# A change to a kernel

A Trainium2 kernel in raw Bass. Each change is traced through the code before it is run; then its result is given, and at the end why.

## The inputs

From the reference program:

~~~python
kernel_name = 'mk_decoder_preln_d2_seqx_r8_989d7f'
~~~

The reference program's inputs, by name, type and shape:

~~~text
x: float32 [64, 64, 128]
ctx_1024: float32 [64, 64, 128]
L0_attn_Wq: float32 [128, 128]
L0_attn_Wk: float32 [128, 128]
L0_attn_Wv: float32 [128, 128]
L0_attn_Wbeta: float32 [128, 4]
L0_attn_Wo: float32 [128, 128]
L0_attn_g_norm: float32 [32]
L0_xattn_Wq: float32 [128, 128]
L0_xattn_Wk: float32 [128, 128]
L0_xattn_Wv: float32 [128, 128]
L0_xattn_Wo: float32 [128, 128]
L0_ffn_Wqkv: float32 [6, 128, 3072]
L0_ffn_q_scale: float32 [6, 64]
L0_ffn_k_scale: float32 [6, 64]
L0_ffn_Wo: float32 [6, 1024, 128]
L0_ffn_ln_g: float32 [6, 128]
L0_ffn_ln_b: float32 [6, 128]
L0_ffn_W1: float32 [6, 128, 682]
L0_ffn_b1: float32 [6, 682]
L0_ffn_W2: float32 [6, 341, 128]
L0_ffn_b2: float32 [6, 128]
L1_attn_Wq: float32 [128, 128]
L1_attn_bq: float32 [128]
L1_attn_Wk: float32 [128, 128]
L1_attn_bk: float32 [128]
L1_attn_Wv: float32 [128, 128]
L1_attn_bv: float32 [128]
L1_attn_Wo: float32 [128, 128]
L1_attn_bo: float32 [128]
L1_xattn_Wi_w: float32 [8, 384]
L1_xattn_Wi_b: float32 [8]
L1_xattn_Wf_w: float32 [8, 384]
L1_xattn_Wf_b: float32 [8]
L1_xattn_gn_w: float32 [128]
L1_xattn_gn_b: float32 [128]
L1_ffn_gate: float32 [128, 16]
L1_ffn_W1: float32 [16, 128, 256]
L1_ffn_b1: float32 [16, 256]
L1_ffn_W2: float32 [16, 256, 128]
L1_ffn_b2: float32 [16, 128]
~~~

## The kernel

This version passes the check below. Parts that the changes do not touch are left out, as marked.

~~~python
from contextlib import ExitStack
import numpy as np
import concourse.bass as bass
from concourse import mybir
F32 = mybir.dt.float32
U32 = mybir.dt.uint32
BF = mybir.dt.bfloat16
ALU = mybir.AluOpType
ACT = mybir.ActivationFunctionType
AX = mybir.AxisListType.X
NT = 32
DEPTH = 6
DI = 341
BLK = [(0, 128), (128, 128), (256, 85)]
NEG = -2.0 ** 100
def shape_constants():
    c = {}
    i = np.arange(128)
    b, s = i // 64, i % 64
    same = b[:, None] == b[None, :]
    c["ident"] = np.eye(128)
    sh = np.zeros((128, 128))
# ... lines 23 to 34 left out
    c["id32"] = np.tile(np.eye(32), (4, 1))
# ... lines 36 to 53 left out
    c["rotc"] = np.tile(np.concatenate([cq, ck], 1), (2, 1))
    c["rots"] = np.tile(np.concatenate([sq, sk], 1), (2, 1))
# ... lines 56 to 59 left out
    c["iota"] = np.tile(np.arange(16.0), (128, 1))
    return {k: np.ascontiguousarray(v, dtype=np.float32) for k, v in c.items()}
MARKS = {}
ENG = ("pe", "act", "dve", "pool")
AB_ORDER = {
# ... lines 65 to 70 left out
DE_ORDER = {
# ... lines 72 to 87 left out
EXPERTS = "ABCDEFGHIJKLMNOP"
C_ORDER = {
# ... lines 90 to 97 left out
NORM = ("d1", "d2", "d3", "d", "d4")
# ... lines 99 to 106 left out
SLOT = {"ab": 12.999, "c": 11.246, "de": 24.357}
BEGIN = {
# ... lines 109 to 112 left out
EMPTIED = {
# ... lines 114 to 120 left out
AB_EMPTIED = {
# ... lines 122 to 127 left out
AB_PAIRS = ("G", "s", "u")
DE_EMPTIED = {
# ... lines 130 to 136 left out
DE_PAIRS = ("s", "G", "u")
class Unit:
    def __init__(self, kind, stage, ring, base, **at):
        self.kind, self.stage, self.ring = kind, stage, ring
        self.base = dict(base)
        self.marks = MARKS[kind + "f" if at.get("last") or at.get("l") == 0 and kind == "C1" else kind]
        self.count = dict.fromkeys(ENG, 0)
        self.at = at
        for e in ENG:
            base[e] += len(self.marks[e])
    def on(self, e, mark):
        return f"{self.stage}_{e}{self.ring}", self.base[e] + self.marks[e].index(mark) + 1
    def name(self, e, mark, sems):
        assert self.marks[e][self.count[e]] == mark, (self.kind, e, mark, self.marks[e][self.count[e]])
        self.count[e] += 1
        return sems[f"{self.stage}_{e}{self.ring}"]
# ... lines 153 to 155 left out
    def __init__(self, eng, sems):
        self.eng, self.sems, self.got = eng, sems, {}
    def wait_ge(self, name, value):
        if self.got.get(name, 0) < value:
            self.eng.wait_ge(self.sems[name], value)
            self.got[name] = value
def ring_units(kinds, stage, rings):
    base = [dict.fromkeys(ENG, 0) for _ in range(rings)]
    out, before = [], [None] * rings
    for n, k in enumerate(kinds):
        if k is None:
            out.append(None)
            continue
        u = Unit(k[0], stage, n % rings, base[n % rings], **k[1])
        u.prev = before[n % rings]
        before[n % rings] = u
        out.append(u)
    return out
def build(nc, din, out, stages=("A", "B", "C", "D", "E", "F"), depth=DEPTH):
    with ExitStack() as ctx:
        def sb(name, shape, dt=F32):
            return ctx.enter_context(nc.sbuf_tensor(name, shape, dt))
        PS = [ctx.enter_context(nc.psum_tensor(f"ps{p}", [128, 1024], F32)) for p in range(4)]
        bank = [PS[i // 2][:, 512 * (i % 2):512 * (i % 2) + 512] for i in range(8)]
# ... lines 180 to 182 left out
        OF = 8192
        O1, O2, OQS = OF, OF + 682, OF + 1066
        WB = sb("WB", [128, OF + 1066 + 128])
        SETS = {
            "a": ("ident", "WA", "lev", "id32", "upd64", "WoA", "gA"),
            "b": ("XWq", "XWk", "XWv", "XWo", "causm", "hm8"),
            "c": ("shift", "bandm", "rotc", "rots", "lng", "lnb", "b1"),
            "d": ("upd", "id64", "hm16", "half", "caus01", "iota", "D_W", "D_b", "D_Wo", "D_bo", "E_W", "E_b", "E_gw", "E_gb", "F_gate", "F_b1", "F_b2"),
        }
        T = {n: sb("t_" + n, list(din[n].shape)) for names in SETS.values() for n in names}
        ident = T["ident"]
        halfn = sb("halfn", [128, 8])
        woA = sb("woA", [128, 128])
        rc = sb("rc", [128, 2, 2, 64])
        rs = sb("rs", [128, 2, 2, 64])
        XS = sb("XS", [128, 4, 128])
        BIG = sb("BIG", [128, 25600])
        BUF = [BIG[:, 6400 * p:6400 * p + 6400] for p in range(4)]
# ... lines 201 to 209 left out
        def bc_mid(ap, n):
            return ap.unsqueeze(1).broadcast_to([ap.shape[0], n, ap.shape[1]])
        def bc(ap, n):
            return ap.unsqueeze(2).broadcast_to([ap.shape[0], ap.shape[1], n])
        def g64(ap):
            return ap.rearrange("p (g j) -> p g j", j=64)
        def v64(ap):
            return ap.rearrange("p (h d) -> p h d", d=64)
        def h3(ap):
            return ap.rearrange("p (h d) -> p h d", d=32)
        AB = ring_units([("AB", dict(t=t)) for t in range(NT)] if "A" in stages else [], "ab", 8)
# ... lines 221 to 229 left out
        CC = ring_units(kinds, "c", 12)
        uC1 = {(u.at["l"], u.at["t"]): u for u in CC if u and u.kind == "C1"}
        uC2 = {(u.at["l"], u.at["g"]): u for u in CC if u and u.kind == "C2"}
        DE = ring_units([("DE", dict(t=t)) for t in range(NT)] if "D" in stages else [], "de", 8)
        last1, last2 = uC1.get((depth - 1, NT - 1)), uC2.get((depth - 1, 7))
        def unit(seq, n):
            return seq[n] if 0 <= n < len(seq) else None
        def x_in(t):
            return f"x{t // 4}", 16
        def c1_x(t, stage):
            got = x_in(t)
            if AB:
                got = AB[t].on("dve", "y")
            if "C" < stage and uC2:
                got = uC2[(depth - 1, t // 4)].on("dve", "x")
            if "D" < stage and DE:
                got = DE[t].on("dve", "xP")
            return got
        def after_one(u):
            return [AB[29 + 2 * u.at["t"]].on("pe", "w")] if AB and u.at["l"] == 0 and u.at["t"] < 2 else []
        def after_two(u):
            if not AB or u.at["l"] or u.at["t"] > 2:
                return []
            return [[AB[31].on("pe", "w"), AB[30].on("pe", "y")], [AB[30].on("pe", "y"), AB[31].on("pe", "y")], [AB[31].on("pe", "y")]][u.at["t"]]
# ... lines 254 to 256 left out
        sems = {n: ctx.enter_context(nc.semaphore("s_" + n)) for n in names}
        block = ctx.enter_context(nc.Block())
        def qkv_free(l):
            return [uC1[(l, NT - 1)].on("pe", "o")]
        def ab_bufs(u):
            b, t = Tiles(), u.at["t"]
            one = BIG[:, 3200 * (t % 4):3200 * (t % 4) + 3200]
            two = BIG[:, 12800 + 3712 * (t % 3):16512 + 3712 * (t % 3)]
            b.xnA, b.xA, b.SQ, b.QKB, b.R = one[:, 0:128], one[:, 128:256], one[:, 256:512], one[:, 512:896], one[:, 896:1024]
            b.TT, b.QM, b.AT, b.CX, b.BT = one[:, 1024:1408], one[:, 1408:1664], one[:, 1664:1792], one[:, 1792:1920], one[:, 1920:2432]
            b.E, b.D, b.X, b.Z, b.W = (one[:, 2432 + 128 * i:2560 + 128 * i] for i in range(5))
            b.ON, b.oT = b.xnA, b.xA
            b.xnB, b.xc, b.On, b.OT = two[:, 0:128], two[:, 128:384], two[:, 3456:3584], two[:, 3584:3712]
            b.k4, b.qT = two[:, 384:896], two[:, 896:1024]
            b.P, b.PT = ([two[:, 1408 + 1024 * n + 512 * i:1920 + 1024 * n + 512 * i] for i in range(2)] for n in range(2))
            b.V9, b.sm, b.st, b.mv = V9[t % 4], sm_[t % 8], st_[t % 8], mv_[t % 8]
            return b
        def before(u, k):
            n = NT * u.at["l"] + u.at["t"] - k
            return uC1[(n // NT, n % NT)] if n >= 0 else None
        def c_bufs(u, h):
            b, n = Tiles(), 2 * (NT * u.at["l"] + u.at["t"]) + int(h)
            one = BIG[:, 2560 * (n % 4):2560 * (n % 4) + 2560]
            two = BIG[:, 10240 + 2048 * (n % 6):12288 + 2048 * (n % 6)]
            b.T1, b.T2, b.sq = one[:, 0:1024], one[:, 1024:2048], one[:, 2048:2560]
            b.qT, b.kT, b.VV, b.P = (two[:, 512 * i:512 * i + 512] for i in range(4))
            b.PT, b.OT = b.qT, b.kT
            return b
        def c_OT(u):
            n = 2 * (NT * u.at["l"] + u.at["t"]) % 6
            two = BIG[:, 10240 + 2048 * n:14336 + 2048 * n].rearrange("p (f c) -> p f c", f=2)
            return two[:, :, 512:1024].rearrange("p f (g c) -> p f g c", c=128)
        def c_xT(u):
            c = 25088 + 128 * (u.at["t"] % 4)
            return BIG[:, c:c + 128]
        def c2_bufs():
            b, buf = Tiles(), BIG[:, 22528:25088]
            b.xn, b.xT, b.hT = buf[:, 0:512], buf[:, 512:1024], buf[:, 1024:2560]
            return b
        def de_bufs(u):
# ... lines 297 to 300 left out
            b.xn1, b.xT1, b.qk, b.sq, b.qn = one[:, 0:128], one[:, 128:256], one[:, 256:512], one[:, 512:768], one[:, 768:1024]
            b.k4, b.qT, b.On, b.oT = one[:, 1024:1536], one[:, 1536:1664], one[:, 3712:3840], one[:, 3840:3968]
            b.P, b.PT = ([one[:, 1664 + 1024 * n + 512 * i:2176 + 1024 * n + 512 * i] for i in range(2)] for n in range(2))
            b.xn2, b.xc, b.k2 = two[:, 0:128], two[:, 128:384], two[:, 384:640]
# ... lines 305 to 310 left out
        def schedule(e):
            due = []
            for seq, order, stage in ((AB, AB_ORDER, "ab"), (CC, C_ORDER, "c"), (DE, DE_ORDER, "de")):
                items = [(o[:-1], int(o[-1])) for o in order[e].split()]
                for n in range(len(seq) + 10):
                    for j, (ph, lag) in enumerate(items):
                        u = unit(seq, n - lag)
                        if u and stage == "c" and (u.kind[1] != ph[0] or ph[1:] in NORM and u.at["l"]):
                            continue
                        if u:
                            due.append((BEGIN[stage][e] + SLOT[stage] * (n + j / len(items)), u, ph[1:] if stage == "c" else ph))
            return [d[1:] for d in sorted(due, key=lambda d: d[0])]
# ... lines 323 to 326 left out
        def take(u, ph, marks, wide, banks):
            nonlocal turn
            turn += turn % wide
            u.bank[ph], u.after[ph] = turn % banks, ()
            for i in range(wide):
                u.after[ph] += full[(turn + i) % banks]
                full[(turn + i) % banks] = tuple((u, *m.split()) for m in marks)
            turn += wide
# ... lines 335 to 356 left out
        AB_READS = {"R": "J", "Q": "J", "q": "D", "d1": "b1", "d2": "b2", "d3": "b3", "d4": "b4", "U": "V", "N": "O", "w": "w",
                    "s0": "s", "s1": "s", "r": "u", "n": "u", "y": "y"}
        def twin(u, rows):
            return PS[u.bank["G"] // 2][rows, :].rearrange("p (k c) -> p k c", k=2)[:, :, 0:256].rearrange("p k (h c) -> p k h c", h=2)
        DE_READS = {"a": "J", "v": "J", "c0": "s", "c1": "s", "r": "u", "n": "u", "w": "w", "ge": "g", "cs": "cs", "md": "om",
# ... lines 362 to 364 left out
        def pair(u, c):
            return PS[u.bank["G"] // 2][:, :].rearrange("p (n c) -> p n c", n=2)[:, :, c:c + 256].rearrange("p n (g j) -> p n g j", j=64)
        def weighted(u):
            return PS[u.bank["u"] // 2][:, :].rearrange("p (n c) -> p n c", n=2)[:, :, 0:72].rearrange("p n (h d) -> p n h d", d=9)
        def program(ab, c1, c2, de, name):
            for u, ph in schedule(name):
                {"AB": ab, "C1": c1, "C2": c2, "DE": de}[u.kind](u, ph)
# ... lines 372 to 376 left out
            def consts(s):
                for n in SETS[s]:
                    eng.dma_start(T[n][:, :], din[n]).then_inc(sems["k_" + s], 16)
# ... lines 380 to 388 left out
            def attn_weights(l):
                b = 4096 * (l % 2)
                eng.dma_start(WB[:, b:b + 3072], din["Wqkv"][l]).then_inc(sems[f"wat{l % 2}"], 16)
                eng.dma_start(WB[:, b + 3072:b + 4096].rearrange("p (g n) -> p g n", g=8),
                              din["Wo"][l].rearrange("(g p) n -> p g n", p=128)).then_inc(sems[f"wat{l % 2}"], 16)
                if l:
                    w.wait_ge("rope", 6 * l)
                eng.dma_start(WB[:, OQS:OQS + 128], din["qs"][l]).then_inc(sems["wq"], 16)
            def ffn_weights(l):
                eng.dma_start(WB[:, O1:O1 + 682], din["W1"][l]).then_inc(sems["wf"], 16)
                eng.dma_start(WB[85:86, O2 + 256:O2 + 384], din["b2r"][l]).then_inc(sems["wf"], 16)
                for i, (r0, n) in enumerate(BLK):
                    eng.dma_start(WB[0:n, O2 + 128 * i:O2 + 128 * i + 128], din["W2"][l, r0:r0 + n, :]).then_inc(sems["wf"], 16)
            def shift(l, g):
                for i in range(4):
                    w.wait_ge(*uC1[(l, 4 * g + i)].on("dve", "o"))
                if g or l:
                    w.wait_ge(*uC2[(l, g - 1) if g else (l - 1, 7)].on("dve", "tr"))
                for r in (0, 64):
                    eng.dma_start(XS[r + 1:r + 64, :, 64:128], y_sb[r:r + 63, 4 * g:4 * g + 4, 64:128]).then_inc(sems["shift"], 16)
            def context(i):
                w.wait_ge(*uC2[(depth - 1, i)].on("dve", "x"))
                eng.dma_start(c_sb[:, 4 * i:4 * i + 4, :], cv[:, 4 * i:4 * i + 4, :]).then_inc(sems[f"c{i}"], 16)
            def expert_weights_1():
                eng.dma_start(WB[:, 0:4096].rearrange("p (e h) -> p e h", e=16),
                              din["F_W1"].rearrange("e d h -> d e h")).then_inc(sems["wm1"], 16)
            def expert_weights_2():
                for i in range(8):
                    eng.dma_start(WB[:, 4096 + 512 * i:4608 + 512 * i].rearrange("p (e k d) -> p e k d", e=2, k=2),
                                  din["F_W2"][2 * i:2 * i + 2].rearrange("e (k p) d -> p e k d", p=128)).then_inc(sems["wm2"], 16)
# ... lines 419 to 458 left out
        def _(te):
            w = Waits(te, sems)
            def mm(o, l, r, start=True, stop=True, check=True):
                return te.matmul(o, l, r, start=start, stop=stop, skip_group_check=not check)
            def tr(o, i):
                n = i.shape[0]
                return te.transpose(o, i, ident[0:n, 0:n])
            def blocks16(dst, lhs, rhs):
                for h in range(4):
                    c = slice(32 * h, 32 * h + 32)
                    for q in range(4):
                        r = slice(32 * q, 32 * q + 32)
                        o = mm(dst[r, c], lhs[r, c], rhs[r, c])
                return o
            def pe_ab(u, ph):
# ... lines 474 to 476 left out
                K = bank[u.bank.get(ph, 0)]
# ... lines 478 to 489 left out
                elif ph in ("G", "D"):
# ... lines 491 to 493 left out
                    qb, kT = b.TT[:, 0:256].rearrange("p (j c) -> p j c", j=2), b.TT[:, 256:384]
                    at = [(K2[h // 2], slice(32 * h, 32 * h + 32), 64 * ((h + half) % 2), 128 * (h % 2)) for h in range(4)]
                    for k, r, q, c in at:
                        mm(k[q:q + 64, c:c + 128].rearrange("p (j c) -> p j c", j=2), kT[r, q:q + 64], qb[r, :, q:q + 64])
                    for k, r, q, c in at:
                        o = mm(k[q + 32:q + 64, c + 64:c + 96], kT[r, q + 32:q + 64], qb[r, 1, q + 32:q + 64])
                elif ph[0] == "a":
                    n = int(ph[1])
                    w.wait_ge(*u.on("dve", f"t{n - 1}"))
                    w.wait_ge(*u.on("pool", "l"))
                    o = blocks16(K, b.BT[:, 128 * n - 128:128 * n], b.D)
                elif ph[0] == "b":
                    w.wait_ge(*u.on("act", "a" + ph[1]))
                    o = blocks16(K, b.E, b.X) if ph[1] < "4" else blocks16(K, b.X, b.E)
                elif ph == "Z":
                    w.wait_ge(*u.on("dve", "R"))
                    w.wait_ge(*u.on("dve", "d4"))
                    o = blocks16(K, b.E, b.R)
                elif ph == "W":
                    w.wait_ge(*u.on("act", "C"))
                    w.wait_ge(*u.on("act", "Z"))
                    for h in range(4):
                        c = slice(32 * h, 32 * h + 32)
                        for q in (0, 64):
                            o = mm(K[q + 32:q + 64, c], b.CX[q:q + 32, c], b.Z[q:q + 32, c])
                elif ph == "V":
                    w.wait_ge(*u.on("act", "W"))
                    for h in range(4):
                        c = slice(32 * h, 32 * h + 32)
                        for r in (slice(32, 64), slice(96, 128)):
                            o = mm(K[r, c], b.E[r, c], b.W[r, c])
                elif ph == "O":
                    w.wait_ge(*u.on("dve", "q"))
                    w.wait_ge(*u.on("dve", "U"))
                    for h in range(4):
                        c = slice(32 * h, 32 * h + 32)
                        for q in (slice(0, 64), slice(64, 128)):
                            o = mm(K[q, c], b.QM[q, 64 * h:64 * h + 64], b.Z[q, c])
                elif ph == "o":
                    w.wait_ge(*u.on("dve", "N"))
                    o = tr(K[:, 0:128], b.ON)
                elif ph == "w":
                    w.wait_ge(*u.on("act", "o"))
                    w.wait_ge("const", 3)
                    o = mm(K[:, 0:128], b.oT, woA[:, :])
                elif ph == "x":
                    w.wait_ge(f"c{t // 4}", 16)
                    tr(K[:, 128:256], c_sb[:, t, :])
                    w.wait_ge(*u.on("dve", "xn2"))
                    o = tr(K[:, 0:128], b.xnB)
                elif ph == "v":
                    w.wait_ge("k_b", 16 * len(SETS["b"]))
                    w.wait_ge(*u.on("act", "x"))
                    o = mm(K[:, 0:128], b.xc[:, 128:256], T["XWv"][:, :])
                elif ph == "q":
                    w.wait_ge("k_b", 16 * len(SETS["b"]))
                    w.wait_ge(*u.on("act", "x"))
                    mm(K[:, 0:128], T["XWq"][:, :], b.xc[:, 0:128])
                    o = mm(K[:, 128:256], T["XWk"][:, :], b.xc[:, 128:256])
                elif ph == "s":
                    w.wait_ge(*u.on("act", "q"))
                    o = scores(u.bank[ph], b.qT, b.k4, 512)
                elif ph[0] == "p":
                    w.wait_ge(*u.on("act", "e" + ph[1]))
                    for i in range(4):
                        o = tr(K[:, 128 * i:128 * i + 128], b.P[int(ph[1])][:, 128 * i:128 * i + 128])
                elif ph == "u":
                    for m in ("v", "p0", "p1"):
                        w.wait_ge(*u.on("act", m))
                    o = weighted16(u.bank[ph], b.PT, b.V9)
                elif ph == "t":
                    w.wait_ge(*u.on("dve", "n"))
                    o = tr(K[:, 0:128], b.On)
                elif ph == "y":
                    w.wait_ge(*u.on("act", "t"))
                    o = mm(K[:, 0:128], b.OT, T["XWo"][:, :])
                o.then_inc(u.name("pe", ph, sems), 1)
            def scores(k, qT, km, n):
                def half(a, bb):
                    return a[:, 0:n].rearrange("p (i b c) -> p i b c", b=2, c=64)[:, :, bb, :]
                for bb in range(2):
                    for g in range(4):
                        r, par = slice(32 * g, 32 * g + 32), 64 * (g % 2)
                        o = mm(half(bank[k + g // 2][par:par + 64, :], bb), qT[r, 64 * bb:64 * bb + 64], half(km[r, :], bb))
                return o
            def weighted16(k, PT, V):
                for j in range(8):
                    c = 128 * (j % 4) + 64 * (j // 4)
                    for n in range(2):
                        for bb in range(2):
                            q, r, v = slice(64 * bb, 64 * bb + 64), slice(64 * (bb ^ n), 64 * (bb ^ n) + 64), 72 * n + 9 * j
                            o = mm(bank[k + n][r, 9 * j:9 * j + 9], PT[n][q, c:c + 64], V[q, v:v + 9])
                return o
            def pe_bank(u, ph):
                for v, e, m in u.after[ph]:
                    w.wait_ge(*v.on(e, m))
                return bank[u.bank[ph]] if ph in u.bank else None
            def half(hf, par):
                return slice(64 * (par ^ hf), 64 * (par ^ hf) + 64)
            def prime(h):
                w.wait_ge("k_a", 16 * len(SETS["a"]))
                for v, e, m in primed[h]:
                    w.wait_ge(*v.on(e, m))
                for i in range(4):
                    o = mm(bank[6 + h][:, 128 * i:128 * i + 128], ident[:, :], ident[:, :], start=(i == 0), stop=(i == 3))
                o.then_inc(sems["prime"], 1)
            def pe_c1(u, ph):
                l, t, h = u.at["l"], u.at["t"], ph[-1]
                K, b = pe_bank(u, ph), c_bufs(u, int(h) if h in "01" else 0)
                if ph == "x":
                    w.wait_ge("const", 3)
                    if l + t == 0:
                        prime(0)
                        prime(1)
                    if l == 0:
                        w.wait_ge(*u.on("dve", "d4"))
                    else:
                        w.wait_ge(*uC2[(l - 1, t // 4)].on("dve", "o"))
                    tr(K[:, 0:128], y_sb[:, t, :]).then_inc(u.name("pe", ph, sems), 1)
                elif ph[0] in "qkv":
                    w.wait_ge(f"wat{l % 2}", 32 * (l // 2 + 1))
                    w.wait_ge(*u.on("act", "x"))
                    c = 4096 * (l % 2) + 1024 * "qkv".index(ph[0]) + 512 * int(h)
                    mm(K, c_xT(u), WB[:, c:c + 512]).then_inc(u.name("pe", ph, sems), 1)
                elif ph[0] in "ab":
                    w.wait_ge(*u.on("pool", "n" + h))
                    for i in range(4):
                        c = 512 * (ph[0] == "b") + 128 * i
                        o = tr(K[:, 128 * i:128 * i + 128], b.T1[:, c:c + 128])
                    o.then_inc(u.name("pe", ph, sems), 1)
                elif ph == "s":
                    for m in ("a0", "b0", "f0", "a1", "b1", "f1"):
                        w.wait_ge(*u.on("act", m))
                    for i in range(8):
                        for hf in range(2):
                            b, K = c_bufs(u, hf), bank[u.bank[f"s{hf}"]]
                            for par in range(2):
                                c, r = slice(64 * i, 64 * i + 64), slice(64 * par, 64 * par + 64)
                                o = mm(K[half(hf, par), c], b.qT[r, c], b.kT[r, c], start=False, stop=i == 7, check=False)
                    o.then_inc(u.name("pe", ph, sems), 1)
                elif ph[0] == "p":
                    w.wait_ge(*u.on("pool", "p" + h))
                    for i in range(4):
                        o = tr(K[:, 128 * i:128 * i + 128], b.P[:, 128 * i:128 * i + 128])
                    o.then_inc(u.name("pe", ph, sems), 1)
                elif ph == "y":
                    for m in ("p0", "v0", "p1", "v1"):
                        w.wait_ge(*u.on("act", m))
                    for hf in range(2):
                        b = c_bufs(u, hf)
                        for i in range(8):
                            hp, par = i // 2, i % 2
                            c, r = 256 * hf + 64 * hp, 128 * hp + half(hf, par).start
                            for bb in range(2):
                                q = slice(64 * bb, 64 * bb + 64)
                                o = mm(bank[u.bank[f"y{bb}"]][64 * par:64 * par + 64, c:c + 64],
                                       b.VV[q, 64 * i:64 * i + 64], b.PT[q, r:r + 64])
                    o.then_inc(u.name("pe", ph, sems), 1)
                elif ph == "o":
                    w.wait_ge(*u.on("act", "o0"))
                    w.wait_ge(*u.on("act", "o1"))
                    for hf in range(2):
                        b = c_bufs(u, hf)
                        for i in range(4):
                            c = 4096 * (l % 2) + 3072 + 512 * hf + 128 * i
                            o = mm(K[:, 0:128], b.OT[:, 128 * i:128 * i + 128], WB[:, c:c + 128], start=(hf + i == 0), stop=(hf + i == 4))
                    o.then_inc(u.name("pe", ph, sems), 1)
            def pe_c2(u, ph):
                l, g = u.at["l"], u.at["g"]
                K, b = pe_bank(u, ph), c2_bufs()
                if ph == "tr":
                    w.wait_ge(*u.on("dve", "tr"))
                    for i in range(4):
                        o = tr(K[:, 128 * i:128 * i + 128], b.xn[:, 128 * i:128 * i + 128])
                    o.then_inc(u.name("pe", ph, sems), 1)
                elif ph[0] in "ga":
                    r0, m = BLK[int(ph[1])]
                    w.wait_ge("wf", 80 * (l + 1))
                    w.wait_ge(*u.on("act", "tr"))
                    c = O1 + r0 + (DI if ph[0] == "g" else 0)
                    mm(K[0:m, :], WB[:, c:c + m], b.xT).then_inc(u.name("pe", ph, sems), 1)
                elif ph == "o":
                    for n in range(3):
                        w.wait_ge(*u.on("dve", f"a{n}"))
                    for i in range(4):
                        for n, (r0, m) in enumerate(BLK):
                            m += n == 2
                            o = mm(K[:, 128 * i:128 * i + 128], b.hT[0:m, 512 * n + 128 * i:512 * n + 128 * i + 128],
                                   WB[0:m, O2 + 128 * n:O2 + 128 * n + 128], start=(n == 0), stop=(n == 2))
                    o.then_inc(u.name("pe", ph, sems), 1)
            def pe_de(u, ph):
                t, b = u.at["t"], de_bufs(u)
                for v, e, m in u.after[ph]:
                    w.wait_ge(*v.on(e, m))
                K = bank[u.bank[ph]]
                if ph == "X1":
                    w.wait_ge("k_d", 16 * len(SETS["d"]))
                    w.wait_ge(*u.on("dve", "xn1"))
                    o = tr(K[:, 0:128], b.xn1)
                elif ph == "J":
                    w.wait_ge(*u.on("act", "X1"))
                    o = mm(K[:, 0:384], b.xT1, T["D_W"][:, :])
                elif ph == "T":
                    w.wait_ge(*u.on("dve", "qn"))
                    tr(K[:, 0:128], b.qn[:, 0:128])
                    o = tr(K[:, 128:256], b.qn[:, 128:256])
                elif ph == "s":
                    w.wait_ge(*u.on("act", "T"))
                    o = scores(u.bank[ph], b.qT, b.k4, 512)
                elif ph in ("p0", "p1"):
                    w.wait_ge(*u.on("pool", "m" + ph[1]))
                    for i in range(4):
                        o = tr(K[:, 128 * i:128 * i + 128], b.P[int(ph[1])][:, 128 * i:128 * i + 128])
                elif ph == "u":
                    w.wait_ge(*u.on("dve", "v"))
                    for m in ("p0", "p1"):
                        w.wait_ge(*u.on("act", m))
                    o = weighted16(u.bank[ph], b.PT, b.V9)
                elif ph == "t":
                    w.wait_ge(*u.on("dve", "n"))
                    o = tr(K[:, 0:128], b.On)
                elif ph == "w":
                    w.wait_ge(*u.on("act", "t"))
                    o = mm(K[:, 0:128], b.oT, T["D_Wo"][:, :])
                elif ph == "xc":
                    w.wait_ge(f"c{t // 4}", c_again)
                    tr(K[:, 128:256], c_sb[:, t, :])
                    w.wait_ge(*u.on("dve", "xn2"))
                    o = tr(K[:, 0:128], b.xn2)
                elif ph == "g":
                    w.wait_ge(*u.on("act", "xc"))
                    xT, cT = b.xc[:, 0:128], b.xc[:, 128:256]
                    mm(K[:, 0:16], xT, T["E_W"][:, 0:16], stop=False)
                    mm(K[:, 0:16], cT, T["E_W"][:, 16:32], start=False, stop=False)
                    o = mm(K[:, 0:16], cT, T["E_W"][:, 32:48], start=False)
                elif ph == "cs":
                    w.wait_ge(*u.on("dve", "ls"))
                    o = mm(K[:, 0:8], T["upd"][:, :], b.sm[:, 2, 8:16])
                elif ph == "G":
                    w.wait_ge(*u.on("pool", "gb"))
                    for n in range(2):
                        for i in range(2):
                            tr(bank[u.bank[ph] + n][:, 256 + 128 * i:384 + 128 * i], b.GB[:, 256 * n + 128 * i:256 * n + 128 * i + 128])
                    w.wait_ge(*u.on("act", "xc"))
                    o = scores(u.bank[ph], b.xc[:, 0:128], b.k2, 256)
                elif ph == "om":
                    w.wait_ge(*u.on("dve", "mm"))
                    for q in range(2):
                        o = mm(K[64 * q:64 * q + 64, 0:8], T["id64"][:, :], b.sm[:, 3, 8 + 8 * q:16 + 8 * q])
                elif ph == "ct":
                    w.wait_ge(*u.on("dve", "C"))
                    for i in range(4):
                        o = tr(K[:, 128 * i:128 * i + 128], b.C[:, 128 * i:128 * i + 128])
                elif ph == "av":
                    w.wait_ge(*u.on("act", "vc"))
                    w.wait_ge(*u.on("act", "ct"))
                    for h in range(8):
                        c = 256 * (h // 4) + 128 * (h % 2) + 64 * (h // 2 % 2)
                        for q in (slice(0, 64), slice(64, 128)):
                            o = mm(K[q, 17 * h:17 * h + 17], b.CT[q, c:c + 64], b.V17[q, 17 * h:17 * h + 17])
                elif ph == "X3":
                    w.wait_ge(*u.on("dve", "xn3"))
                    o = tr(K[:, 0:128], b.xn3)
                elif ph == "g3":
                    w.wait_ge(*u.on("act", "X3"))
                    o = mm(K[:, 0:16], b.xT3, T["F_gate"][:, :])
                elif ph == "gT":
                    w.wait_ge(*u.on("dve", "gg"))
                    o = tr(K[0:16, 0:128], b.M)
                elif ph == "b2":
                    w.wait_ge(*u.on("act", "gT"))
                    o = mm(K[:, 0:128], b.GT, T["F_b2"][0:16, :])
                elif ph[0] == "h":
                    c = 256 * EXPERTS.index(ph[1])
                    w.wait_ge("wm1", 16)
                    w.wait_ge(*u.on("act", "X3"))
                    mm(K[:, 0:128], WB[:, c:c + 128], b.xT3)
                    o = mm(K[:, 128:256], WB[:, c + 128:c + 256], b.xT3)
                elif ph[0] == "o":
                    e_ = EXPERTS.index(ph[1])
                    c = 4096 + 256 * e_
                    w.wait_ge("wm2", 128)
                    w.wait_ge(*u.on("act", "h" + ph[1]))
                    w.wait_ge(*u.on("act", "k" + ph[1]))
                    mm(K[:, 0:128], b.hid[e_ % 4][:, 0:128], WB[:, c:c + 128], stop=False)
                    o = mm(K[:, 0:128], b.hid[e_ % 4][:, 128:256], WB[:, c + 128:c + 256], start=False)
                o.then_inc(u.name("pe", ph, sems), 1)
            program(pe_ab, pe_c1, pe_c2, pe_de, "pe")
        @block.scalar
        def _(se):
            w = Waits(se, sems)
            def copy(o, i):
                return se.activation(o, i, ACT.Copy)
            def act(o, i, f, bias=None, scale=None):
                kw = {}
                if bias is not None:
                    kw["bias"] = bias
                if scale is not None:
                    kw["scale"] = scale
                return se.activation(o, i, f, **kw)
            loaded = [None]
            def table(name):
                if loaded[0] != name:
                    se.preload_act_table_set(name)
                    loaded[0] = name
            table("natural_log_exp_and_others")
            w.wait_ge("k_a", 16 * len(SETS["a"]))
            def restore(o, K):
                copy(o[0:64, :], K[0:64, 0:128])
                copy(o[64:128, 0:64], K[64:128, 64:128])
                return copy(o[64:128, 64:128], K[64:128, 0:64])
            def act_ab(u, ph):
                b, sm = ab_bufs(u), ab_bufs(u).sm
                K = bank[u.bank[{"j": "J", "C": "G", "D": "G"}.get(ph, ph)]] if ph[0] != "e" else None
                if ph[0] == "e":
                    w.wait_ge(*u.on("pool", "u" + ph[1]))
                    o = act(b.P[int(ph[1])], b.P[int(ph[1])], ACT.Exp)
                else:
                    w.wait_ge(*u.on("pe", {"j": "J", "C": "D"}.get(ph, ph)))
                if ph == "X":
                    o = copy(b.xA, K[:, 0:128])
                elif ph == "J":
                    o = act(b.SQ, K[:, 0:256], ACT.Square)
                elif ph == "j":
                    o = act(sm[:, 1, 0:4], K[:, 384:388], ACT.Exp, scale=-1.0)
                elif ph == "T":
                    o = copy(b.TT, K[:, 0:384])
                elif ph == "D":
                    o = copy(b.AT.rearrange("p (k h c) -> p k h c", k=2, h=2), twin(u, slice(None))[:, :, :, 64:96])
                elif ph == "C":
                    for q in (slice(0, 32), slice(64, 96)):
                        o = copy(b.CX[q, :].rearrange("p (k h c) -> p k h c", k=2, h=2), twin(u, q)[:, :, :, 96:128])
                elif ph[0] == "a":
                    o = copy(b.X, K[:, 0:128])
                elif ph == "Z":
                    o = copy(b.Z, K[:, 0:128])
                elif ph == "W":
                    for q in (slice(32, 64), slice(96, 128)):
                        o = copy(b.W[q, :], K[q, 0:128])
                elif ph == "O":
                    o = act(b.SQ[:, 0:128], K[:, 0:128], ACT.Square)
                elif ph == "o":
                    o = copy(b.oT, K[:, 0:128])
                elif ph == "x":
                    o = copy(b.xc, K[:, 0:256])
                elif ph == "v":
                    w.wait_ge("const", 2)
                    o = copy(b.V9[:, :].rearrange("p (h d) -> p h d", d=9)[:, :, 0:8], K[:, 0:128].rearrange("p (h d) -> p h d", d=8))
                elif ph == "q":
                    w.wait_ge("k_b", 16 * len(SETS["b"]))
                    copy(b.qT, K[:, 0:128])
                    for i in range(4):
                        o = act(b.k4[:, 128 * i:128 * i + 128], K[:, 128:256], ACT.Copy, scale=T["hm8"][:, i:i + 1])
                elif ph[0] == "p":
                    o = copy(b.PT[int(ph[1])], K)
                elif ph == "t":
                    o = restore(b.OT, K)
                o.then_inc(u.name("act", ph, sems), 1)
            def act_c1(u, ph):
                h = ph[-1]
                b = c_bufs(u, int(h) if h in "01" else 0)
                K = None if ph in "eh" else bank[u.bank[{"o": "y", "f": "s"}.get(ph[0], ph[0]) + ph[1:]]]
                two, three, four = before(u, 2), before(u, 3), before(u, 4)
                if ph == "x":
                    w.wait_ge(*u.on("pe", "x"))
                    for m in ("q0", "q1", "k0", "k1", "v0", "v1") if four else ():
                        w.wait_ge(*four.on("pe", m))
                    copy(c_xT(u)[0:64, :], K[0:64, 0:128])
                    o = copy(g64(c_xT(u)[64:128, :])[:, :, 1:64], g64(K[64:128, 0:128])[:, :, 0:63])
                elif ph[0] in "qk":
                    w.wait_ge(*u.on("pe", ph))
                    if ph[0] == "k":
                        w.wait_ge(*u.on("dve", "r" + h))
                    elif two:
                        w.wait_ge(*two.on("dve", "l" + h))
                    for s in after_one(u):
                        w.wait_ge(*s)
                    o = act(b.sq, K, ACT.Square)
                elif ph[0] == "v":
                    w.wait_ge(*u.on("pe", ph))
                    if three:
                        w.wait_ge(*three.on("pe", "y"))
                    for s in after_two(u):
                        w.wait_ge(*s)
                    o = copy(b.VV, K)
                elif ph[0] in "ab":
                    w.wait_ge(*u.on("pe", ph))
                    if three:
                        w.wait_ge(*three.on("pe", "y"))
                        w.wait_ge(*three.on("pe", "o"))
                    for s in after_two(u):
                        w.wait_ge(*s)
                    o = copy(b.qT if ph[0] == "a" else b.kT, K)
                elif ph == "e":
                    table("natural_log_exp_and_others")
                    w.wait_ge(*u.on("dve", "n"))
                    o = act(sm_[u.at["t"] % 4][:, 5, 0:32], sm_[u.at["t"] % 4][:, 2, 0:32], ACT.Ln)
                elif ph == "h":
                    table("natural_log_exp_and_others")
                    w.wait_ge(*u.on("act", "e"))
                    o = act(sm_[u.at["t"] % 4][:, 5, 0:32], sm_[u.at["t"] % 4][:, 5, 0:32], ACT.Exp, scale=-0.5)
                elif ph[0] == "s":
                    table("natural_log_exp_and_others")
                    w.wait_ge(*u.on("dve", ph))
                    if three:
                        w.wait_ge(*three.on("pe", "p" + h))
                    for s in after_two(u):
                        w.wait_ge(*s)
                    for i in range(8):
                        m = 8 * int(h) + i
                        sm = sm_[u.at["t"] % 4]
                        o = act(b.P[:, 64 * i:64 * i + 64], K[:, 64 * i:64 * i + 64], ACT.Exp, bias=sm[:, 3, m:m + 1])
                elif ph[0] == "f":
                    one = before(u, 1)
                    if one:
                        w.wait_ge(*one.on("act", "s" + h))
                    else:
                        w.wait_ge("prime", 1 + int(h))
                        w.wait_ge("k_c", 16 * len(SETS["c"]))
                    o = copy(g64(K), bc_mid(T["bandm"][:, :], 8))
                elif ph[0] == "p":
                    w.wait_ge(*u.on("pe", ph))
                    o = copy(b.PT, K)
                elif ph[0] == "o":
                    w.wait_ge(*u.on("pe", "y"))
                    o = copy(c_OT(u)[:, :, :, 64 * int(h):64 * int(h) + 64], K.rearrange("p (f g i) -> p f g i", f=2, i=64))
                o.then_inc(u.name("act", ph, sems), 1)
            def act_c2(u, ph):
                l, g = u.at["l"], u.at["g"]
                K, b = bank[u.bank[ph]] if ph != "sh" else None, c2_bufs()
                if ph == "sh":
                    for i in range(4):
                        w.wait_ge(*uC1[(l, 4 * g + i)].on("dve", "o"))
                    if g or l:
                        w.wait_ge(*uC2[(l, g - 1) if g else (l - 1, 7)].on("dve", "tr"))
                    o = copy(XS[:, :, 0:64], y_sb[:, 4 * g:4 * g + 4, 0:64])
                elif ph == "tr":
                    w.wait_ge(*u.on("pe", "tr"))
                    o = act(b.xT, K, ACT.Identity, bias=T["lnb"][:, l:l + 1], scale=T["lng"][:, l:l + 1])
                elif ph[0] == "g":
                    n = int(ph[1])
                    m = BLK[n][1]
                    table("gelu_and_others")
                    w.wait_ge(*u.on("pe", ph))
                    w.wait_ge("ones", 1)
                    o = act(b.hT[0:m, 512 * n:512 * n + 512], K[0:m, :], ACT.Gelu, bias=T["b1"][0:m, 6 * l + 3 + n:6 * l + 4 + n])
                o.then_inc(u.name("act", ph, sems), 1)
            def act_de(u, ph):
                t, b, sm = u.at["t"], de_bufs(u), de_bufs(u).sm
                if ph in ("ln", "lx", "e0", "e1", "g1", "g2", "ex", "em", "x3"):
                    table("natural_log_exp_and_others")
                K = bank[u.bank[ph]] if ph in u.bank else None
                if ph in u.bank and ph[0] != "h":
                    w.wait_ge(*u.on("pe", ph))
                if ph == "X1":
                    o = copy(b.xT1, K[:, 0:128])
                elif ph == "sq":
                    w.wait_ge(*u.on("dve", "a"))
                    o = act(b.sq, b.qk, ACT.Square)
                elif ph == "T":
                    w.wait_ge("k_b", 16 * len(SETS["b"]))
                    copy(b.qT, K[:, 0:128])
                    for i in range(4):
                        o = act(b.k4[:, 128 * i:128 * i + 128], K[:, 128:256], ACT.Copy, scale=T["hm8"][:, i:i + 1])
                elif ph == "ln":
                    w.wait_ge(*u.on("dve", "n0"))
                    o = act(sm[:, 5, 0:32], sm[:, 2, 0:32], ACT.Ln)
                elif ph == "lx":
                    w.wait_ge(*u.on("act", "ln"))
                    o = act(sm[:, 5, 0:32], sm[:, 5, 0:32], ACT.Exp, scale=-0.5)
                elif ph in ("e0", "e1"):
                    w.wait_ge(*u.on("dve", "c" + ph[1]))
                    o = act(b.P[int(ph[1])], b.P[int(ph[1])], ACT.Exp, scale=0.25 / 1.5)
                elif ph in ("p0", "p1"):
                    o = copy(b.PT[int(ph[1])], K)
                elif ph == "t":
                    o = restore(b.oT, K)
                elif ph == "xc":
                    w.wait_ge("k_d", 16 * len(SETS["d"]))
                    copy(b.xc, K[:, 0:256])
                    for i in range(2):
                        o = act(b.k2[:, 128 * i:128 * i + 128], K[:, 128:256], ACT.Copy, scale=T["hm16"][:, i:i + 1])
                elif ph == "vc":
                    w.wait_ge(f"c{t // 4}", c_again)
                    w.wait_ge("const", 2)
                    if t >= 3:
                        w.wait_ge(*DE[t - 3].on("pe", "av"))
                    o = copy(b.V17[:, :].rearrange("p (h d) -> p h d", d=17)[:, :, 0:16], c_sb[:, t, :].rearrange("p (h d) -> p h d", d=16))
                elif ph == "g1":
                    w.wait_ge(*u.on("dve", "ab"))
                    o = act(sm[:, 1, 24:32], sm[:, 1, 16:24], ACT.Exp, scale=-1.0)
                elif ph == "g2":
                    w.wait_ge(*u.on("act", "g1"))
                    o = act(sm[:, 2, 0:8], sm[:, 1, 24:32], ACT.Ln, bias=1.0)
                elif ph == "ex":
                    w.wait_ge(*u.on("pool", "d2"))
                    o = act(b.Dm, b.Dm, ACT.Exp)
                elif ph == "em":
                    w.wait_ge(*u.on("dve", "md"))
                    o = act(sm[:, 4, 8:16], sm[:, 4, 0:8], ACT.Exp, scale=-1.0)
                elif ph == "ct":
                    o = copy(b.CT, K)
                elif ph == "h2":
                    w.wait_ge(*u.on("dve", "h2"))
                    o = act(b.H2, b.H, ACT.Square)
                elif ph == "X3":
                    o = copy(b.xT3, K[:, 0:128])
                elif ph == "x3":
                    w.wait_ge(*u.on("dve", "m3"))
                    o = act(b.L, bank[u.bank["g3"]][:, 0:16], ACT.Exp, bias=sm[:, 1, 0:1])
                elif ph == "gT":
                    o = copy(b.GT, K[0:16, 0:128])
                elif ph[0] in "hk":
                    e_, half = EXPERTS.index(ph[1]), "hk".index(ph[0])
                    w.wait_ge(*u.on("pe", "h" + ph[1]))
                    if e_ >= 4:
                        w.wait_ge(*u.on("pe", "o" + EXPERTS[e_ - 4]))
                    o = act(b.hid[e_ % 4][:, 128 * half:128 * half + 128], bank[u.bank["h" + ph[1]]][:, 128 * half:128 * half + 128], ACT.Relu,
                            bias=T["F_b1"][:, 2 * e_ + half:2 * e_ + half + 1])
                o.then_inc(u.name("act", ph, sems), 1)
            program(act_ab, act_c1, act_c2, act_de, "act")
        @block.vector
        def _(ve):
            w = Waits(ve, sems)
            def tt(o, a, b, op):
                return ve.tensor_tensor(o, a, b, op)
            def ts(o, a, s1, s2, op0, op1=None):
                if op1 is None:
                    return ve.tensor_scalar(o, a, s1, None, op0)
                return ve.tensor_scalar(o, a, s1, s2, op0, op1)
            def stt(o, a, s, b, op0, op1):
                return ve.scalar_tensor_tensor(out=o, in0=a, scalar=s, in1=b, op0=op0, op1=op1)
            def red(o, a, op, negate=False):
                return ve.tensor_reduce(o, a, AX, op, negate=negate)
            w.wait_ge("k_a", 16 * len(SETS["a"]))
            w.wait_ge("const", 2)
            ts(woA[:, :], T["WoA"][:, :], T["gA"][:, 0:1], None, ALU.mult).then_inc(sems["const"], 1)
            def dve_ab(u, ph):
                t, b, sm = u.at["t"], ab_bufs(u), ab_bufs(u).sm
                x = x_sb[:, t, :]
                K = bank[u.bank[AB_READS[ph].replace("D", "G")]] if ph in AB_READS else None
                if ph in AB_READS:
                    w.wait_ge(*u.on("pe", AB_READS[ph]))
                if ph in ("st", "st2"):
                    if ph == "st":
# ... lines 1039 to 1079 left out
                elif ph == "q":
                    w.wait_ge(*u.on("act", "C"))
                    o = tt(b.QM.rearrange("p (k h c) -> p k h c", k=2, h=2), twin(u, slice(None))[:, :, :, 0:64],
                           T["upd64"][:, :].unsqueeze(1).unsqueeze(1).broadcast_to([128, 2, 2, 64]), ALU.mult)
                elif ph == "m":
# ... lines 1085 to 1096 left out
                elif ph == "U":
                    w.wait_ge(*u.on("act", "Z"))
                    for r in (slice(32, 64), slice(96, 128)):
                        o = tt(b.Z[r, :], b.Z[r, :], K[r, 0:128], ALU.subtract)
                elif ph == "so":
# ... lines 1102 to 1121 left out
                elif ph == "n":
                    w.wait_ge(*u.on("dve", "r"))
                    o = tt(b.On.rearrange("p (n h d) -> p n h d", n=2, d=8), weighted(u)[:, :, :, 0:8],
                           sm[:, 4, 0:16].rearrange("p (n h) -> p n h", n=2).unsqueeze(3).broadcast_to([128, 2, 8, 8]), ALU.mult)
                o.then_inc(u.name("dve", ph, sems), 1)
            def dve_c1(u, ph):
# ... lines 1128 to 1151 left out
                else:
# ... lines 1153 to 1155 left out
                    s8 = 16 * int(h) + 8 * a
                    m8 = slice(8 * int(h), 8 * int(h) + 8)
                    if ph[0] in "qk":
                        K = bank[u.bank[ph]]
                        c = slice(512 * a, 512 * a + 512)
                        w.wait_ge(*u.on("act", ph))
                        w.wait_ge("rope", 6 * (l + 1))
# ... lines 1163 to 1232 left out
            def dve_de(u, ph):
                t, b, sm = u.at["t"], de_bufs(u), de_bufs(u).sm
                x = x_sb[:, t, :]
                if ph in DE_READS:
                    w.wait_ge(*u.on("pe", DE_READS[ph]))
                    K = bank[u.bank[DE_READS[ph]]]
# ... lines 1239 to 1294 left out
                elif ph == "n":
                    w.wait_ge(*u.on("dve", "r"))
                    o = tt(b.On.rearrange("p (n h d) -> p n h d", n=2, d=8), weighted(u)[:, :, :, 0:8],
                           sm[:, 4, 0:16].rearrange("p (n h) -> p n h", n=2).unsqueeze(3).broadcast_to([128, 2, 8, 8]), ALU.mult)
                elif ph == "w":
# ... lines 1300 to 1425 left out
        def _(pe_):
            w = Waits(pe_, sems)
            def tt(o, a, b, op):
                return pe_.tensor_tensor(o, a, b, op)
            def inv_root(o, a, n):
                return pe_.tensor_tensor(o, a, halfn[:, 0:n], ALU.pow)
# ... lines 1432 to 1504 left out
            def pool_c2(u, ph):
                w.wait_ge(*u.on("dve", "ep"))
                inv_root(sm_[4][:, 0, 8:12], sm_[4][:, 0, 0:4], 4).then_inc(u.name("pool", ph, sems), 1)
            def pool_de(u, ph):
# ... lines 1509 to 1520 left out
                elif ph in ("m0", "m1"):
                    P = b.P[int(ph[1])]
# ... lines 1523 to 1541 left out
def layout(inp):
# ... lines 1543 to 1548 left out
    d["gA"] = np.tile(f["L0_attn_g_norm"], 4).reshape(128, 1)
# ... lines 1550 to 1581 left out
def kernel(**inputs):
# ... lines 1583 to 1587 left out
    for name, a in layout(inputs).items():
        arrays[f"in_{name}"] = a
        din[name] = nc.dram_tensor(f"in_{name}", a.shape, _mybir.dt.from_np(a.dtype), kind="ExternalInput").ap()
    out = nc.dram_tensor("out_0", (4096, 128), F32, kind="ExternalOutput").ap()
# ... lines 1592 to 1595 left out
~~~

## The check

Each version is built for the chip and then run in the instruction-level simulator with its race detector on. The run must end, and the outputs must be finite and agree with the reference within bounds. A version can fail by a data race, a semaphore race, a deadlock, NaN or inf, wrong values, a read of memory that it has not written, or a refusal by the build. The simulator fills memory that was never written with NaN and refuses most reads of bytes that still belong to an earlier tile. The race detector takes semaphore waits and drains, with what follows from them, as order. Queue order serves between TensorE's matmuls and transposes, except in the row-tile case below; on another engine it does not order a compute instruction's write after an earlier compute instruction's read, whatever the distance. It also counts as data races, when nothing orders them, two engines on one PSUM bank and 32-partition quadrant, reads included; two matmuls from different row tiles of one tiling mode into one bank and quadrant; and two Pool instructions in which different Q7 cores both read or both write the same 16 partitions, the cores being counted from each operand's start partition. A wait on an engine's compute instruction covers its earlier compute instructions. Most reads of SBUF or PSUM bytes last written under another tensor's name are refused, padding included.

## Change 1, to the kernel above

~~~diff
--- before.py
+++ after.py
@@ -563,7 +563,7 @@
                     o = weighted16(u.bank[ph], b.PT, b.V9)
                 elif ph == "t":
                     w.wait_ge(*u.on("dve", "n"))
-                    o = tr(K[:, 0:128], b.On)
+                    o = unturn(K, b.On)
                 elif ph == "y":
                     w.wait_ge(*u.on("act", "t"))
                     o = mm(K[:, 0:128], b.OT, T["XWo"][:, :])
@@ -575,6 +575,12 @@
                     for g in range(4):
                         r, par = slice(32 * g, 32 * g + 32), 64 * (g % 2)
                         o = mm(half(bank[k + g // 2][par:par + 64, :], bb), qT[r, 64 * bb:64 * bb + 64], half(km[r, :], bb))
+                return o
+            def unturn(K, On):
+                for n in range(2):
+                    for bb in range(2):
+                        r, c = slice(64 * (bb ^ n), 64 * (bb ^ n) + 64), slice(64 * n, 64 * n + 64)
+                        o = mm(K[c, 64 * bb:64 * bb + 64], On[r, c], ident[r, r])
                 return o
             def weighted16(k, PT, V):
                 for j in range(8):
@@ -711,7 +717,7 @@
                     o = weighted16(u.bank[ph], b.PT, b.V9)
                 elif ph == "t":
                     w.wait_ge(*u.on("dve", "n"))
-                    o = tr(K[:, 0:128], b.On)
+                    o = unturn(K, b.On)
                 elif ph == "w":
                     w.wait_ge(*u.on("act", "t"))
                     o = mm(K[:, 0:128], b.oT, T["D_Wo"][:, :])
@@ -798,10 +804,6 @@
                     loaded[0] = name
             table("natural_log_exp_and_others")
             w.wait_ge("k_a", 16 * len(SETS["a"]))
-            def restore(o, K):
-                copy(o[0:64, :], K[0:64, 0:128])
-                copy(o[64:128, 0:64], K[64:128, 64:128])
-                return copy(o[64:128, 64:128], K[64:128, 0:64])
             def act_ab(u, ph):
                 b, sm = ab_bufs(u), ab_bufs(u).sm
                 K = bank[u.bank[{"j": "J", "C": "G", "D": "G"}.get(ph, ph)]] if ph[0] != "e" else None
@@ -847,7 +849,7 @@
                 elif ph[0] == "p":
                     o = copy(b.PT[int(ph[1])], K)
                 elif ph == "t":
-                    o = restore(b.OT, K)
+                    o = copy(b.OT, K[:, 0:128])
                 o.then_inc(u.name("act", ph, sems), 1)
             def act_c1(u, ph):
                 h = ph[-1]
@@ -967,7 +969,7 @@
                 elif ph in ("p0", "p1"):
                     o = copy(b.PT[int(ph[1])], K)
                 elif ph == "t":
-                    o = restore(b.oT, K)
+                    o = copy(b.oT, K[:, 0:128])
                 elif ph == "xc":
                     w.wait_ge("k_d", 16 * len(SETS["d"]))
                     copy(b.xc, K[:, 0:256])
~~~

### Trace

1. The hunks, in order.
- `pe_ab`, phase `t`: one full transpose of `b.On` into `K[:, 0:128]` becomes `unturn(K, b.On)`. It touches the bank of `t` and the `pe` increment of `t`.
- New helper `unturn`: four matmuls with 64-row stationary slices of `On`, 64x64 blocks of `ident` as moving operand, and 64x64 outputs in one bank.
- `pe_de`, phase `t`: the same replacement for the DE stage.
- ScalarE: `restore`, three copies with a half swap, is removed.
- `act_ab`, phase `t`: one copy of `K[:, 0:128]` into `b.OT`.
- `act_de`, phase `t`: one copy of `K[:, 0:128]` into `b.oT`.

2. Does `unturn` put the values where `restore` put them?
The old bank held K[d, s] = On[s, d]. `restore` kept rows 0-63 as they were, and for rows 64-127 it exchanged the two 64-column halves.
The new code uses `r = 64 * (bb ^ n)` and `c = 64 * n`. The four trips are:
- n=0, bb=0: r=0:64, c=0:64, output K[0:64, 0:64] = On[0:64, 0:64].T.
- n=0, bb=1: r=64:128, c=0:64, output K[0:64, 64:128] = On[64:128, 0:64].T.
- n=1, bb=0: r=64:128, c=64:128, output K[64:128, 0:64] = On[64:128, 64:128].T. This is the old K[64:128, 64:128], which `restore` moved to columns 0:64.
- n=1, bb=1: r=0:64, c=64:128, output K[64:128, 64:128] = On[0:64, 64:128].T, the old K[64:128, 0:64].
All four blocks match, and all 128x128 elements are written, so the values are right.

3. Are the operands legal?
The stationary operand `On[r, c]` is 64 partitions by 64 columns starting at 0 or 64. The moving operand `ident[r, r]` has the same start partition, and its diagonal block is a 64x64 identity. The output starts at partition 0 or 64 and lies in PSUM. All are fp32. Start partitions 0 and 64 are permitted tile positions, and each output has 64 columns, well inside one bank. The name `unturn` is bound in the same enclosing function before `program(...)` calls the phases, so the lookup succeeds.

4. Do the accumulate bits damage a neighbour block?
Each `mm` has `start=True, stop=True`. The n=0, bb=1 matmul clears the bits of the bank over quadrants 0 and 1, where bb=0 has already written. Only bits are cleared, not data, and no later matmul adds to these blocks. No value is lost that way.

5. In which PE tiles do the four matmuls run, and which bank x quadrant does each one write?
The row tile comes from the start partition of the SBUF operands and the column tile from the output's start partition. All four are 64x64, so the tiling mode is one.
- n=0, bb=0: row tile 0, quadrants 0 and 1 of K.
- n=0, bb=1: row tile 64, quadrants 0 and 1 of K.
- n=1, bb=0: row tile 64, quadrants 2 and 3 of K.
- n=1, bb=1: row tile 0, quadrants 2 and 3 of K.
The first pair sends row tiles 0 and 64 into one bank and the same quadrants. The second pair does so again for quadrants 2 and 3. The columns differ (0:64 against 64:128), but the Trainium skill's PSUM page says that two TensorE writes from different row tiles of one tiling mode into one bank x quadrant collide, and that software must synchronise them. The check names the same case as a data race.

6. Does anything order the two matmuls of a pair?
They are issued back to back in the inner `bb` loop. Only the last one carries `then_inc(u.name("pe", ph, sems), 1)`, and no `wait_ge` stands between them. Queue order between TensorE's matmuls and transposes is accepted by the check except across row tiles, which is exactly this case. The Trainium skill's TensorE page describes concurrent matmuls starting about 4 ns apart in different row groups. Nothing closes the question, so the pair is unordered.

7. Do the other half-tile helpers share this pattern, which would make the reading doubtful?
- `weighted16` writes `bank[k + n][r, ...]` from `PT[n][q, ...]`. For n=0, row tile 0 goes to rows 0:64 and row tile 64 to rows 64:128. For n=1 they cross over, in the other bank. Each bank half receives only one row tile.
- `scores` writes `bank[k + g // 2][par:par + 64, ...]` from `qT[r, ...]` with r=32g. Groups 0 and 1 go to different halves of bank k, and 2 and 3 to different halves of bank k+1. Each place again has one row tile.
- C1 phase `y` separates `bb` by `bank[u.bank[f"y{bb}"]]`, and phase `s` separates by `half(hf, par)` and by bank.
These printed helpers give each bank half one row tile; `unturn` puts both in the single bank K. The reading stands.

8. The ScalarE side.
`act_ab` and `act_de` in phase `t` still wait on `u.on("pe", "t")`, whose increment sits on the fourth matmul. The one copy writes all of `b.OT` or `b.oT`, as the three copies did, and the increment is still a single one, so the mark counts are unchanged. `b.On` is covered by the wait on `dve` `n`. This part closes.

9. Weighing.
The dataflow, the values, the operand rules and the semaphore counts hold. The one fault is in `unturn`: its n=0 pair writes quadrants 0 and 1 of one bank, and its n=1 pair quadrants 2 and 3, each from row tiles 0 and 64 with no order between them. It occurs on every schedule, first in the AB stage's phase `t` of unit 0. The forecast is a data race reported by the detector on these PSUM writes.

Verdict before the run: it fails with a data race (chance of passing: 4 in 100).

### Result

The version failed with a data race.

~~~text
PsumBankConflict: PSUM bank conflict (core 0): PE WRITE(ps3) and the earlier PE WRITE(ps3) both use PSUM bank 6, partitions 0-31, and nothing orders them: the earlier instruction is PE instruction #809 and engine PE is only synchronized with PE instructions through #784. PSUM collision: two Tensor Engine matmuls from different row tiles (stationary operands at SBUF partitions 0 and 64, tiling mode 64x64) write the same PSUM bank quadrant (partitions 0-63 and 0-63) without ordering. The PE array runs different row tiles of one tiling mode concurrently; on trn2 this is NRT error 1004 (PSUM_COLLISION) at 4 or more fp32 columns per matmul and silently wrong sums at 1-2 columns.
Prior Instruction I-1502 :  PE Matmult out=[dt.float32@ps3_set:[[1024, 64], [1, 64]]] in=[dt.float32@t_ident_set:[[128, 64], [1, 64]], dt.float32@BIG_set+16256:[[25600, 64], [1, 64]]] start_tensor_calc=True stop_tensor_calc=True tile_size=(64, 64) tile_position=(0, 0) 
Current Instruction I-1503 :  PE Matmult out=[dt.float32@ps3_set+64:[[1024, 64], [1, 64]]] in=[dt.float32@t_ident_set+8256:[[128, 64], [1, 64]], dt.float32@BIG_set+1654656:[[25600, 64], [1, 64]]] start_tensor_calc=True stop_tensor_calc=True tile_size=(64, 64) tile_position=(64, 0) 
~~~

## Trying a fix

Step 5, with step 6, found this fault. I-1502 and I-1503 are the n=0 trips of `unturn`: row tiles 0 and 64, one bank (6 in `ps3`), partitions 0-63, columns 0 and 64. A repair can use one row tile per output quadrant.

~~~diff
--- before.py
+++ after.py
@@ -581,5 +581,5 @@
                     for bb in range(2):
                         r, c = slice(64 * (bb ^ n), 64 * (bb ^ n) + 64), slice(64 * n, 64 * n + 64)
-                        o = mm(K[c, 64 * bb:64 * bb + 64], On[r, c], ident[r, r])
+                        o = mm(K[c, 64 * bb:64 * bb + 64], On[:, c], ident[:, r])
                 return o
             def weighted16(k, PT, V):
~~~

Every matmul now contracts all 128 partitions from row tile 0, so queue order serves. `ident[:, r]` selects rows r of `On[:, c]`, the same four blocks as before; the other products are zeros times written, finite values. Both stages are mended through the shared helper. Banks, waits and increments stay. The remaining risks are the 128x64 tile form at output partition 64 and a second fault hidden by the first; both look small. Chance of passing: 93 in 100.

The patched version passed the check.

The run confirms that contracting all 128 partitions from row tile 0 leaves no unordered pair and keeps the values within the bounds; the patched version was not run on a chip. The patch cures the fault and adds no wait. It gives up only the 64-row contractions: each sum now has 128 products instead of 64, and the 64 added ones are zero. ScalarE's single copy stays. A wait between the matmuls of a pair would also have served. The DE use of `unturn` is mended by the same line, but no run tested it alone.

## Why change 1 failed

Queue order serves between TensorE's matmuls and transposes except across row tiles: two row tiles of one tiling mode may not write one bank and quadrant unordered. The check and the Trainium skill's PSUM page both give this rule. Before the change, one transpose of all 128 partitions of `b.On` wrote the bank, so there was only one row tile. A chip would be harmed too: these matmuls have 64 columns, and the page gives error 1004 from 4 upward.

The trace in hindsight. Steps 5 and 6 decided it, and they hold: the row tiles of the n=0 pair, then the missing wait between them. Step 7's contrast also holds for `scores`, `weighted16` and the C1 phases. The result settles that the n=0 pair is met first. The failing run ended before the n=1 pair, in quadrants 2 and 3, was reported; in the patched version both pairs read all 128 partitions. That the failing unit is AB unit 0 is likely; the stationary operand's offset equals 12800 + 3456, the start of `b.On` for t % 3 = 0.

To carry over. When matmuls use only part of the array's rows, as after a full-array transpose is split, list for each one the start partition of its SBUF operands beside its output bank and quadrants, and look for two different row tiles of one tiling mode landing in one quadrant of a bank with no wait between them.
